# A change to a kernel

A Trainium2 kernel in raw Bass. Each change is traced through the code before it is run; then its result is given, and at the end why.

## The inputs

From the reference program:

~~~python
kernel_name = 'mk_xattn_ffn_d1_seqx_r8_b68cb5'
~~~

The reference program's inputs, by name, type and shape:

~~~text
x: float32 [8, 256, 128]
ctx_1024: float32 [8, 256, 128]
L0_xattn_W_Q: float32 [128, 128]
L0_xattn_W_K: float32 [128, 128]
L0_xattn_W_V: float32 [128, 128]
L0_xattn_W_O: float32 [128, 128]
L0_ffn_Wr: float32 [128, 8]
L0_ffn_br: float32 [8]
L0_ffn_W1: float32 [8, 128, 256]
L0_ffn_b1: float32 [8, 256]
L0_ffn_W2: float32 [8, 256, 128]
L0_ffn_b2: float32 [8, 128]
~~~

## The kernel

This version passes the check below. Parts that the changes do not touch are left out, as marked.

~~~python
from contextlib import ExitStack
import concourse.bass as bass
from concourse import mybir
F32 = mybir.dt.float32
F32R = mybir.dt.float32r
U32 = mybir.dt.uint32
ALU = mybir.AluOpType
ACT = mybir.ActivationFunctionType
AX = mybir.AxisListType
P = 128
EPS = 1e-5
def build(nc, x, ctx_t, w_attn, wr, br, w1, b1_t, w2, b2, out):
    B, S, D = x.shape
    H, DH = 8, D // 8
    E, HID = w1.shape[0], w1.shape[2]
    TT = S // P
    HC = HID // P
    PAIRS = H // 2
    UNITS = TT * TT
    HQ = H * P
    BANK = 512
    SCALE = float(DH) ** -0.5
    assert D == P and S == 256 and UNITS == 4
    with ExitStack() as stack:
        def sb(name, shape, dt=F32):
            return stack.enter_context(nc.sbuf_tensor(name, shape, dt))
        def ps(name, shape, dt=F32):
            return stack.enter_context(nc.psum_tensor(name, shape, dt))
        def sem(name):
            return stack.enter_context(nc.semaphore(name))
        ident = sb("ident", [P, P])
# ... lines 32 to 34 left out
        w_qkvo = sb("w_qkvo", [P, 4, D])
        w1_sb = sb("w1_sb", [P, E, HID])
        w1_hi = sb("w1_hi", [P, E, HID], F32R)
        w1_lo = sb("w1_lo", [P, E, HID], F32R)
# ... lines 39 to 46 left out
        ctxT_in = sb("ctxT_in", [P, S])
# ... lines 48 to 52 left out
        xn = sb("xn", [P, TT, D])
        xnT = sb("xnT", [P, S])
        q_parts = sb("q_parts", [P, 2, S], F32R)
        k_parts = sb("k_parts", [P, 2, S], F32R)
        k_stack = sb("k_stack", [P, PAIRS, S], F32R)
        q_stack = sb("q_stack", [P, PAIRS, 2, S], F32R)
        v_pad = sb("v_pad", [P, TT, H, 32])
        q_scratch = nc.dram_tensor("q_scratch", (P, 2, S), F32, kind="Internal").ap()
        k_scratch = nc.dram_tensor("k_scratch", (2, P, 2, S), F32, kind="Internal").ap()
# ... lines 62 to 76 left out
        x1n = sb("x1n", [P, TT, D])
        x1T_hi = sb("x1T_hi", [P, S], F32R)
        x1T_lo = sb("x1T_lo", [P, S], F32R)
        logits = sb("logits", [P, TT, E])
# ... lines 81 to 91 left out
        gates = sb("gates", [P, TT, E])
        gatesT = sb("gatesT", [E, S])
        hT = sb("hT", [P, 2, HC, S])
        acc = sb("acc", [P, TT, D])
        y_out = sb("y_out", [P, TT, D])
# ... lines 97 to 99 left out
        misc_ps = ps("misc_ps", [P, BANK])
        wq_in, w1_in, w2_in, small_in = sem("wq_in"), sem("w1_in"), sem("w2_in"), sem("small_in")
        x_ln_in, x_res_in, ctx_in = sem("x_ln_in"), sem("x_res_in"), sem("ctx_in")
        zeroed, ident_made, pool_made = sem("zeroed"), sem("ident_made"), sem("pool_made")
        neg_ident_made, v_zeroed, stacks_free = sem("neg_ident_made"), sem("v_zeroed"), sem("stacks_free")
        w1_hi_made, w1_lo_made, wr_hi_made, wr_lo_made = (
            sem("w1_hi_made"), sem("w1_lo_made"), sem("wr_hi_made"), sem("wr_lo_made"))
        ln1_step, ln1_var_made, ln1_rstd_made, xn_made = (
            sem("ln1_step"), sem("ln1_var_made"), sem("ln1_rstd_made"), sem("xn_made"))
        xnT_done, xnT_taken = sem("xnT_done"), sem("xnT_taken")
        q_done, q_hi_made, q_lo_made, q_spilled = (
            sem("q_done"), sem("q_hi_made"), sem("q_lo_made"), sem("q_spilled"))
        k_done, k_hi_made, k_lo_made, k_spilled = (
            sem("k_done"), sem("k_hi_made"), sem("k_lo_made"), sem("k_spilled"))
        k_spilled2, k_stack_in, q_stack_in = sem("k_spilled2"), sem("k_stack_in"), sem("q_stack_in")
        v_done, v_taken = sem("v_done"), sem("v_taken")
# ... lines 116 to 120 left out
        av_done, heads_taken, wo_done, x1_made = (
            sem("av_done"), sem("heads_taken"), sem("wo_done"), sem("x1_made"))
        ln2_step, ln2_var_made, ln2_rstd_made, x1n_made = (
            sem("ln2_step"), sem("ln2_var_made"), sem("ln2_rstd_made"), sem("x1n_made"))
        x1T_done, x1T_hi_made, x1T_lo_made = sem("x1T_done"), sem("x1T_hi_made"), sem("x1T_lo_made")
        router_done, logits_made, router_step, rel_made, rel_exp_made, gates_made = (
            sem("router_done"), sem("logits_made"), sem("router_step"), sem("rel_made"),
            sem("rel_exp_made"), sem("gates_made"))
        gatesT_done, gatesT_taken, b2_done, b2_added = (
            sem("gatesT_done"), sem("gatesT_taken"), sem("b2_done"), sem("b2_added"))
        h_done, relu_made, y_done, gated, stored = (
            sem("h_done"), sem("relu_made"), sem("y_done"), sem("gated"), sem("stored"))
        ROUTER_STEPS = 9
        B2_AFTER = 2
        def wait(eng, semaphore, n):
            if not (isinstance(n, int) and n <= 0):
                eng.wait_ge(semaphore, n)
        def pipeline(eng, step):
            step(0, True, True, False, False)
            step(1, True, True, True, False)
            with eng.Fori(2, B - 1) as i:
                step(i, True, True, True, True)
            step(B - 1, True, False, True, True)
            step(B, False, False, True, True)
            step(B + 1, False, False, False, True)
        OLD = 3
        SLOTS = E
        def expert_up_at(slot, new, old):
            if slot < OLD:
                return (2, E - OLD + slot) if old else None
            return (1, slot - OLD) if new else None
        def expert_down_at(slot, new, old):
            if slot <= OLD:
                return (2, E - OLD - 1 + slot) if old else None
            return (1, slot - OLD - 1) if new else None
        block = stack.enter_context(nc.Block())
        @block.sync
        def _(sp):
# ... lines 159 to 181 left out
            def restack_q(b):
                sp.wait_ge(q_hi_made, b + 1)
                sp.wait_ge(q_lo_made, b + 1)
                sp.dma_start(q_scratch, q_parts[:].bitcast(F32)).then_inc(q_spilled, 16)
                sp.wait_ge(q_spilled, 16 * (b + 1))
                to_stack(lambda copy: q_scratch, lambda row, odd: q_stack[row:row + 32, :, odd, :], q_stack_in)
# ... lines 188 to 190 left out
            def step(i, attend, prepare, new, old):
# ... lines 192 to 194 left out
                    load_residual(i)
                if prepare:
                    restack_k(i + 1)
                if old:
                    store(i - 2)
                if prepare:
                    restack_q(i + 1)
            sp.dma_start(x_ln[:], x[0].rearrange("(t p) d -> p t d", p=P)).then_inc(x_ln_in, 16)
            sp.dma_start(w_qkvo[:], w_attn).then_inc(wq_in, 16)
            sp.dma_start(ctxT_in[:], ctx_t[0]).then_inc(ctx_in, 16)
            sp.dma_start(wr_sb[:], wr).then_inc(small_in, 16)
            sp.dma_start(br_sb[:], br.unsqueeze(0).to_broadcast([P, E])).then_inc(small_in, 16)
            sp.dma_start(b1_sb[:], b1_t).then_inc(small_in, 16)
            sp.dma_start(b2_sb[:], b2).then_inc(small_in, 16)
            sp.dma_start(w1_sb[:], w1.rearrange("e d h -> d e h")).then_inc(w1_in, 16)
            sp.dma_start(w2_sb[:], w2.rearrange("e (c p) d -> p (e c) d", p=P)).then_inc(w2_in, 16)
            restack_k(0)
            restack_q(0)
            pipeline(sp, step)
            sp.wait_ge(stored, 16 * (B + 1))
        @block.tensor
        def _(pe):
            def transpose_xn(b, new):
                pe.wait_ge(xn_made, b + 1)
                if new:
                    pe.wait_ge(logits_made, b - 1)
                else:
                    pe.wait_ge(k_hi_made, b + 1)
                    pe.wait_ge(k_lo_made, b + 1)
                for t in range(TT):
                    mm = nc.tensor.transpose(misc_ps[:, t * P:(t + 1) * P], xn[:, t, :], ident[:])
                mm.then_inc(xnT_done, 1)
            def project_q(b):
                pe.wait_ge(xnT_taken, b + 1)
                nc.tensor.matmul(misc_ps[:, 0:S], w_qkvo[:, 0, :], xnT[:], start=True, stop=True).then_inc(q_done, 1)
            def project_k(b, new):
                pe.wait_ge(ctx_in, 16 * (b + 1))
                if new:
                    pe.wait_ge(x1_made, b - 1)
                elif b > 0:
                    pe.wait_ge(v_taken, b)
                nc.tensor.matmul(misc_ps[:, 0:S], w_qkvo[:, 1, :], ctxT_in[:], start=True, stop=True).then_inc(k_done, 1)
            def project_v(b):
                for t in range(TT):
                    mm = nc.tensor.matmul(misc_ps[:, S + t * P:S + (t + 1) * P], ctxT_in[:, t * P:(t + 1) * P],
                                          w_qkvo[:, 2, :], start=True, stop=True)
                mm.then_inc(v_done, 1)
            def scores(b, u):
                n, kt, qt = UNITS * b + u, u // TT, u % TT
                if u == 0:
# ... lines 245 to 253 left out
            def subtract_max(b, u):
                pe.wait_ge(max_made, UNITS * b + u + 1)
                m4 = shift_m[:, u % 2, :].unsqueeze(1).to_broadcast([P, BANK // P, P])
                for half in range(2):
                    mm = nc.tensor.matmul(score_ps[:, u % 2, half * BANK:(half + 1) * BANK], neg_ident[:], m4,
                                          start=False, stop=True, skip_group_check=True)
                    if u == UNITS - 2 and half == 0:
                        mm.then_inc(stacks_free, 16)
                mm.then_inc(shifted, 1)
# ... lines 263 to 281 left out
            def project_out(b, attend):
                pe.wait_ge(heads_taken, b + 1)
                if attend:
                    pe.wait_ge(v_taken, b + 2)
                for t in range(TT):
                    mm = nc.tensor.matmul(misc_ps[:, t * P:(t + 1) * P], headsT[:, t * P:(t + 1) * P],
                                          w_qkvo[:, 3, :], start=True, stop=True)
                mm.then_inc(wo_done, 1)
            def transpose_x1n(b, prepare):
                pe.wait_ge(x1n_made, b + 1)
                if prepare:
                    pe.wait_ge(k_hi_made, b + 3)
                    pe.wait_ge(k_lo_made, b + 3)
                for t in range(TT):
                    mm = nc.tensor.transpose(misc_ps[:, t * P:(t + 1) * P], x1n[:, t, :], ident[:])
                mm.then_inc(x1T_done, 1)
            def route(b):
                pe.wait_ge(x1T_hi_made, b + 1)
                pe.wait_ge(x1T_lo_made, b + 1)
                if isinstance(b, int) and b == 0:
                    pe.wait_ge(wr_hi_made, 1)
                    pe.wait_ge(wr_lo_made, 1)
                for t in range(TT):
                    for n, (xt, w) in enumerate(((x1T_lo, wr_hi), (x1T_hi, wr_lo), (x1T_hi, wr_hi))):
                        mm = nc.tensor.matmul(misc_ps[:, t * E:(t + 1) * E], xt[:, t * P:(t + 1) * P], w[:],
                                              start=(n == 0), stop=(n == 2))
                mm.then_inc(router_done, 1)
            def transpose_gates(b, prepare):
                pe.wait_ge(gates_made, b + 1)
                if prepare:
                    pe.wait_ge(xnT_taken, b + 3)
                for t in range(TT):
                    mm = nc.tensor.transpose(misc_ps[0:E, S + t * P:S + (t + 1) * P], gates[:, t, :], ident[:])
                mm.then_inc(gatesT_done, 1)
            def gated_b2(b, prepare):
                pe.wait_ge(gatesT_taken, b + 1)
                if prepare:
                    pe.wait_ge(q_hi_made, b + 3)
                    pe.wait_ge(q_lo_made, b + 3)
                for t in range(TT):
                    mm = nc.tensor.matmul(misc_ps[:, t * P:(t + 1) * P], gatesT[:, t * P:(t + 1) * P], b2_sb[:],
                                          start=True, stop=True)
                mm.then_inc(b2_done, 1)
            def expert_up(b, e):
                n = E * b + e
                if e == 0:
                    pe.wait_ge(x1T_hi_made, b + 1)
                    pe.wait_ge(x1T_lo_made, b + 1)
                if e == 0 and isinstance(b, int) and b == 0:
                    pe.wait_ge(w1_hi_made, 1)
                    pe.wait_ge(w1_lo_made, 1)
                wait(pe, relu_made, n)
                for c in range(HC):
                    for k, (w, xt) in enumerate(((w1_lo, x1T_hi), (w1_hi, x1T_lo), (w1_hi, x1T_hi))):
                        mm = nc.tensor.matmul(h_ps[:, c * S:(c + 1) * S], w[:, e, c * P:(c + 1) * P], xt[:],
                                              start=(k == 0), stop=(k == 2))
                mm.then_inc(h_done, 1)
            def expert_down(b, e):
                n = E * b + e
                pe.wait_ge(relu_made, n + 1)
                wait(pe, gated, n - 1)
                for t in range(TT):
                    for c in range(HC):
                        mm = nc.tensor.matmul(y_ps[:, e % 2, t * D:(t + 1) * D], hT[:, e % 2, c, t * P:(t + 1) * P],
                                              w2_sb[:, e * HC + c, :], start=(c == 0), stop=(c == HC - 1))
                mm.then_inc(y_done, 1)
            def step(i, attend, prepare, new, old):
                for slot in range(SLOTS):
                    if up := expert_up_at(slot, new, old):
                        expert_up(i - up[0], up[1])
                    if down := expert_down_at(slot, new, old):
                        expert_down(i - down[0], down[1])
                    if slot == 0:
                        if attend:
                            scores(i, 0)
                            scores(i, 1)
                        if new:
                            project_out(i - 1, attend)
                    if slot == 1:
                        if attend:
                            subtract_max(i, 0)
                        if prepare:
                            project_k(i + 1, new)
                        if attend:
                            subtract_max(i, 1)
                    if slot == 2:
                        if new:
                            transpose_x1n(i - 1, prepare)
                        if attend:
                            scores(i, 2)
                            scores(i, 3)
                    if slot == 3:
                        if new:
                            route(i - 1)
                        if attend:
                            subtract_max(i, 2)
                    if slot == 4:
                        if attend:
                            subtract_max(i, 3)
                        if prepare:
                            transpose_xn(i + 1, new)
                    if slot == 5:
                        if new:
                            transpose_gates(i - 1, prepare)
                        if prepare:
                            project_q(i + 1)
                    if slot == 6 and new:
                        gated_b2(i - 1, prepare)
                    if slot == 7 and attend:
                        attend_values(i, prepare, new)
            pe.wait_ge(ident_made, 1)
            pe.wait_ge(wq_in, 16)
            project_k(0, False)
            transpose_xn(0, False)
            project_q(0)
            pe.wait_ge(q_hi_made, 1)
            pe.wait_ge(q_lo_made, 1)
            project_v(0)
            pe.wait_ge(neg_ident_made, 1)
            pe.wait_ge(w2_in, 16)
            pe.wait_ge(small_in, 64)
            pipeline(pe, step)
        @block.scalar
        def _(act):
            def take(dst, src, done, b, made):
                act.wait_ge(done, b + 1)
                nc.scalar.activation(dst, src, ACT.Copy).then_inc(made, 1)
            def take_xnT(b):
                wait(act, q_done, b)
                take(xnT[:], misc_ps[:, 0:S], xnT_done, b, xnT_taken)
            def take_q_hi(b):
                wait(act, q_spilled, 16 * b)
                take(q_parts[:, 0, :], misc_ps[:, 0:S], q_done, b, q_hi_made)
            def take_k_hi(b):
                wait(act, k_spilled, 16 * b)
                take(k_parts[:, 0, :], misc_ps[:, 0:S], k_done, b, k_hi_made)
            def take_v(b):
                wait(act, av_done, b)
                if isinstance(b, int) and b == 0:
                    act.wait_ge(v_zeroed, 1)
                dst = v_pad[:].rearrange("p k (j o) (a d) -> p (k j) (o a) d", o=2, d=DH)[:, :, 0:4:3, :]
                take(dst, misc_ps[:, S:2 * S].rearrange("p (n o d) -> p n o d", o=2, d=DH), v_done, b, v_taken)
            def exponentiate(b, u):
                n = UNITS * b + u
                act.wait_ge(shifted, n + 1)
                if u == 0:
                    wait(act, attn0_made, b)
                else:
                    wait(act, attn_made, (UNITS - 1) * (b - 1) + u)
                nc.scalar.activation(e_sb[:, u, :], score_ps[:, u % 2, :], ACT.Exp, scale=SCALE).then_inc(exp_made, 1)
            def invert_sum(b, u):
                n = UNITS * b + u
                act.wait_ge(sum_made, n + 1)
                nc.scalar.activation(log_sum[:, u, :], e_sum[:, u, :], ACT.Ln).then_inc(log_made, 1)
                act.wait_ge(log_made, n + 1)
                nc.scalar.activation(e_rcp[:, u, :], log_sum[:, u, :], ACT.Exp, scale=-1.0).then_inc(rcp_made, 1)
            def take_heads(b):
                wait(act, wo_done, b)
                take(headsT[:], misc_ps[:, 0:S], av_done, b, heads_taken)
            def take_x1T_hi(b):
                wait(act, h_done, E * b)
                take(x1T_hi[:], misc_ps[:, 0:S], x1T_done, b, x1T_hi_made)
            def router_exp(b):
                act.wait_ge(rel_made, b + 1)
                nc.scalar.activation(rel_exp[:], rel[:], ACT.Exp).then_inc(rel_exp_made, 1)
            def take_gatesT(b, prepare):
                wait(act, b2_done, b)
                if prepare:
                    act.wait_ge(q_done, b + 3)
                take(gatesT[:], misc_ps[0:E, S:2 * S], gatesT_done, b, gatesT_taken)
            def relu(b, e):
                n = E * b + e
                act.wait_ge(h_done, n + 1)
                wait(act, y_done, n - 1)
                for c in range(HC):
                    op = nc.scalar.activation(hT[:, e % 2, c, :], h_ps[:, c * S:(c + 1) * S], ACT.Relu,
                                              bias=b1_sb[:, e * HC + c:e * HC + c + 1])
                op.then_inc(relu_made, 1)
            def step(i, attend, prepare, new, old):
                for slot in range(SLOTS):
                    if up := expert_up_at(slot, new, old):
                        relu(i - up[0], up[1])
                    if slot == 1:
                        if attend:
                            exponentiate(i, 0)
                        if prepare:
                            take_k_hi(i + 1)
                    if slot == 2:
                        if new:
                            take_x1T_hi(i - 1)
                        if attend:
                            exponentiate(i, 1)
                    if slot == 3 and attend:
                        invert_sum(i, 0)
                        exponentiate(i, 2)
                    if slot == 4:
                        if attend:
                            invert_sum(i, 1)
                        if new:
                            router_exp(i - 1)
                        if attend:
                            exponentiate(i, 3)
                        if prepare:
                            take_xnT(i + 1)
                    if slot == 5:
                        if new:
                            take_gatesT(i - 1, prepare)
                        if prepare:
                            take_q_hi(i + 1)
                        if attend:
                            invert_sum(i, 2)
                    if slot == 6 and attend:
                        invert_sum(i, 3)
                    if slot == 7:
                        if attend:
                            take_heads(i)
                        if prepare:
                            take_v(i + 1)
            nc.scalar.preload_act_table_set("natural_log_exp_and_others")
            act.wait_ge(small_in, 64)
            take_k_hi(0)
            take_xnT(0)
            take_q_hi(0)
            take_v(0)
            pipeline(act, step)
        @block.vector
        def _(dve):
# ... lines 509 to 534 left out
            def ln1_begin(b):
                dve.wait_ge(x_ln_in, 16 * (b + 1))
                norm_stats(x_ln, ln1_stats, ln1_step)
# ... lines 538 to 543 left out
            def ln2_end(b):
                dve.wait_ge(ln2_rstd_made, b + 1)
                wait(dve, x1T_done, b)
                for t in range(TT):
                    op = nc.vector.tensor_scalar(x1n[:, t, :], x1[:, t, :], ln2_mv[:, t, 0:1], ln2_rstd[:, t:t + 1],
                                                 ALU.subtract, ALU.mult)
                op.then_inc(x1n_made, 1)
            def low_part(dst, hi, hi_made, b, made):
                dve.wait_ge(hi_made, b + 1)
                nc.vector.tensor_tensor(dst, misc_ps[:, 0:S], hi.bitcast(F32), ALU.subtract).then_inc(made, 1)
            def q_lo(b):
                low_part(q_parts[:, 1, :], q_parts[:, 0, :], q_hi_made, b, q_lo_made)
            def k_lo(b):
                low_part(k_parts[:, 1, :], k_parts[:, 0, :], k_hi_made, b, k_lo_made)
            def x1T_low(b):
                wait(dve, h_done, E * b)
                low_part(x1T_lo[:], x1T_hi[:], x1T_hi_made, b, x1T_lo_made)
            def head_max(b, u):
                dve.wait_ge(scores_done, UNITS * b + u + 1)
                nc.vector.tensor_reduce(shift_m[:, u % 2, :], score_ps[:, u % 2, :].rearrange("p (h q) -> p q h", h=H),
                                        AX.X, ALU.max).then_inc(max_made, 1)
# ... lines 565 to 572 left out
                                        ALU.mult).then_inc(attn_made, 1)
            def take_logits(b):
                dve.wait_ge(router_done, b + 1)
                nc.vector.tensor_tensor(logits[:], misc_ps[:, 0:TT * E].rearrange("p (t e) -> p t e", e=E),
                                        br_sb[:].unsqueeze(1).to_broadcast([P, TT, E]), ALU.add).then_inc(logits_made, 1)
            def choose_experts(b):
                at = ROUTER_STEPS * b
# ... lines 580 to 626 left out
            def add_b2(b):
                dve.wait_ge(b2_done, b + 1)
                dve.wait_ge(gated, E * b + B2_AFTER + 1)
                nc.vector.tensor_tensor(acc[:].rearrange("p t d -> p (t d)"), misc_ps[:, 0:S],
                                        acc[:].rearrange("p t d -> p (t d)"), ALU.add).then_inc(b2_added, 1)
            def step(i, attend, prepare, new, old):
                f, g = i - 1, i - 2
                if attend:
                    head_max(i, 0)
                if prepare:
                    ln1_begin(i + 1)
                if new:
                    add_residual(f)
                norm_vars(i + 1 if prepare else None, f if new else None)
                if attend:
                    head_max(i, 1)
                if old:
                    add_expert(g, 4)
                if prepare:
                    k_lo(i + 1)
                if new:
                    ln2_end(f)
                if old:
                    add_expert(g, 5)
                if new:
                    x1T_low(f)
                if attend:
                    head_max(i, 2)
                if old:
                    add_expert(g, 6)
                if attend:
                    head_max(i, 3)
                if new:
                    take_logits(f)
                    dve.wait_ge(logits_made, f + 1)
                if old:
                    add_expert(g, 7)
                if new:
# ... lines 665 to 667 left out
                if new:
                    make_gates(f)
                    add_expert(f, 0)
                if prepare:
                    q_lo(i + 1)
                if new:
                    add_expert(f, 1)
                if attend:
                    normalize(i, 2)
                if new:
                    add_expert(f, 2)
                    add_b2(f)
                if attend:
                    normalize(i, 3)
                if new:
                    add_expert(f, 3)
            ln1_begin(0)
            norm_vars(0, None)
            nc.vector.memset(q_stack[:].bitcast(F32), 0.0).then_inc(stacks_free, 16)
            nc.vector.memset(v_pad[:], 0.0).then_inc(v_zeroed, 1)
            nc.vector.memset(y_out[:], 0.0).then_inc(stored, 16)
            dve.wait_ge(ident_made, 1)
            nc.vector.tensor_scalar(neg_ident[:], ident[:], -1.0, None, ALU.mult).then_inc(neg_ident_made, 1)
            k_lo(0)
            q_lo(0)
            dve.wait_ge(small_in, 64)
            nc.vector.tensor_copy(wr_hi[:], wr_sb[:]).then_inc(wr_hi_made, 1)
            dve.wait_ge(wr_hi_made, 1)
            nc.vector.tensor_tensor(wr_lo[:], wr_sb[:], wr_hi[:].bitcast(F32), ALU.subtract).then_inc(wr_lo_made, 1)
            dve.wait_ge(w1_in, 16)
            nc.vector.tensor_copy(w1_hi[:], w1_sb[:]).then_inc(w1_hi_made, 1)
            dve.wait_ge(pool_made, 1)
            pipeline(dve, step)
        @block.gpsimd
        def _(pool):
            def rstd(b, var, var_made, dst, made):
                pool.wait_ge(var_made, b + 1)
                nc.gpsimd.tensor_tensor(dst[:], var[:], neg_half[:], ALU.pow).then_inc(made, 1)
            def ln1_end(b):
                pool.wait_ge(ln1_var_made, b + 1)
# ... lines 708 to 726 left out
            def normalize(b, u):
                kt, qt = u // TT, u % TT
                pool.wait_ge(rcp_made, UNITS * b + u + 1)
                wait(pool, av_done, b)
                nc.gpsimd.tensor_tensor(attn[:, kt, :, qt * P:(qt + 1) * P],
                                        e_sb[:, u, :].rearrange("p (h q) -> p h q", h=H),
                                        e_rcp[:, u, :].unsqueeze(1).to_broadcast([P, H, P]),
                                        ALU.mult).then_inc(attn0_made, 1)
# ... lines 735 to 751 left out
            for e in range(E):
                op = nc.gpsimd.memset(iota8[:, e:e + 1], float(e))
            op.then_inc(pool_made, 1)
            pool.wait_ge(w1_hi_made, 1)
            nc.gpsimd.tensor_tensor(w1_lo[:], w1_sb[:], w1_hi[:].bitcast(F32), ALU.subtract).then_inc(w1_lo_made, 1)
            pipeline(pool, step)
def kernel(x, ctx_1024, L0_xattn_W_Q, L0_xattn_W_K, L0_xattn_W_V, L0_xattn_W_O, L0_ffn_Wr, L0_ffn_br,
           L0_ffn_W1, L0_ffn_b1, L0_ffn_W2, L0_ffn_b2):
# ... lines 760 to 762 left out
    E, HID = L0_ffn_b1.shape
# ... lines 764 to 777 left out
    for name, a in given.items():
        a = np.ascontiguousarray(a)
        arrays[f"in_{name}"] = a
        args.append(nc.dram_tensor(f"in_{name}", a.shape, mybir.dt.from_np(a.dtype), kind="ExternalInput").ap())
    shape = tuple(np.asarray(x).shape)
    args.append(nc.dram_tensor("out_y", shape, F32, kind="ExternalOutput").ap())
# ... lines 784 to 787 left out
~~~

## The check

Each version is built for the chip and then run in the instruction-level simulator with its race detector on. The run must end, and the outputs must be finite and agree with the reference within bounds. A version can fail by a data race, a semaphore race, a deadlock, NaN or inf, wrong values, a read of memory that it has not written, or a refusal by the build. The simulator fills memory that was never written with NaN and refuses most reads of bytes that still belong to an earlier tile.

## Change 1, to the kernel above

~~~diff
--- before.py
+++ after.py
@@ -131,7 +131,7 @@
         h_done, relu_made, y_done, gated, stored = (
             sem("h_done"), sem("relu_made"), sem("y_done"), sem("gated"), sem("stored"))
         ROUTER_STEPS = 9
-        B2_AFTER = 2
+        B2_AFTER = 1
         def wait(eng, semaphore, n):
             if not (isinstance(n, int) and n <= 0):
                 eng.wait_ge(semaphore, n)
@@ -195,10 +195,9 @@
                     load_residual(i)
                 if prepare:
                     restack_k(i + 1)
+                    restack_q(i + 1)
                 if old:
                     store(i - 2)
-                if prepare:
-                    restack_q(i + 1)
             sp.dma_start(x_ln[:], x[0].rearrange("(t p) d -> p t d", p=P)).then_inc(x_ln_in, 16)
             sp.dma_start(w_qkvo[:], w_attn).then_inc(wq_in, 16)
             sp.dma_start(ctxT_in[:], ctx_t[0]).then_inc(ctx_in, 16)
@@ -206,34 +205,37 @@
             sp.dma_start(br_sb[:], br.unsqueeze(0).to_broadcast([P, E])).then_inc(small_in, 16)
             sp.dma_start(b1_sb[:], b1_t).then_inc(small_in, 16)
             sp.dma_start(b2_sb[:], b2).then_inc(small_in, 16)
+            restack_k(0)
+            restack_q(0)
             sp.dma_start(w1_sb[:], w1.rearrange("e d h -> d e h")).then_inc(w1_in, 16)
             sp.dma_start(w2_sb[:], w2.rearrange("e (c p) d -> p (e c) d", p=P)).then_inc(w2_in, 16)
-            restack_k(0)
-            restack_q(0)
             pipeline(sp, step)
             sp.wait_ge(stored, 16 * (B + 1))
         @block.tensor
         def _(pe):
-            def transpose_xn(b, new):
-                pe.wait_ge(xn_made, b + 1)
-                if new:
-                    pe.wait_ge(logits_made, b - 1)
-                else:
-                    pe.wait_ge(k_hi_made, b + 1)
-                    pe.wait_ge(k_lo_made, b + 1)
-                for t in range(TT):
-                    mm = nc.tensor.transpose(misc_ps[:, t * P:(t + 1) * P], xn[:, t, :], ident[:])
-                mm.then_inc(xnT_done, 1)
+            def transpose_tokens(b1, b2):
+                if b1 is not None:
+                    pe.wait_ge(xn_made, b1 + 1)
+                    pe.wait_ge(k_hi_made, b1 + 1)
+                    pe.wait_ge(k_lo_made, b1 + 1)
+                if b2 is not None:
+                    pe.wait_ge(x1n_made, b2 + 1)
+                if b1 is not None:
+                    for t in range(TT):
+                        mm = nc.tensor.transpose(misc_ps[:, t * P:(t + 1) * P], xn[:, t, :], ident[:])
+                    mm.then_inc(xnT_done, 1)
+                if b2 is not None:
+                    for t in range(TT):
+                        mm = nc.tensor.transpose(misc_ps[:, S + t * P:S + (t + 1) * P], x1n[:, t, :], ident[:])
+                    mm.then_inc(x1T_done, 1)
             def project_q(b):
                 pe.wait_ge(xnT_taken, b + 1)
                 nc.tensor.matmul(misc_ps[:, 0:S], w_qkvo[:, 0, :], xnT[:], start=True, stop=True).then_inc(q_done, 1)
-            def project_k(b, new):
+            def project_k(b):
                 pe.wait_ge(ctx_in, 16 * (b + 1))
-                if new:
-                    pe.wait_ge(x1_made, b - 1)
-                elif b > 0:
-                    pe.wait_ge(v_taken, b)
-                nc.tensor.matmul(misc_ps[:, 0:S], w_qkvo[:, 1, :], ctxT_in[:], start=True, stop=True).then_inc(k_done, 1)
+                wait(pe, v_taken, b)
+                wait(pe, heads_taken, b - 1)
+                nc.tensor.matmul(misc_ps[:, S:2 * S], w_qkvo[:, 1, :], ctxT_in[:], start=True, stop=True).then_inc(k_done, 1)
             def project_v(b):
                 for t in range(TT):
                     mm = nc.tensor.matmul(misc_ps[:, S + t * P:S + (t + 1) * P], ctxT_in[:, t * P:(t + 1) * P],
@@ -287,37 +289,33 @@
                     mm = nc.tensor.matmul(misc_ps[:, t * P:(t + 1) * P], headsT[:, t * P:(t + 1) * P],
                                           w_qkvo[:, 3, :], start=True, stop=True)
                 mm.then_inc(wo_done, 1)
-            def transpose_x1n(b, prepare):
-                pe.wait_ge(x1n_made, b + 1)
-                if prepare:
-                    pe.wait_ge(k_hi_made, b + 3)
-                    pe.wait_ge(k_lo_made, b + 3)
-                for t in range(TT):
-                    mm = nc.tensor.transpose(misc_ps[:, t * P:(t + 1) * P], x1n[:, t, :], ident[:])
-                mm.then_inc(x1T_done, 1)
             def route(b):
-                pe.wait_ge(x1T_hi_made, b + 1)
-                pe.wait_ge(x1T_lo_made, b + 1)
                 if isinstance(b, int) and b == 0:
                     pe.wait_ge(wr_hi_made, 1)
                     pe.wait_ge(wr_lo_made, 1)
                 for t in range(TT):
                     for n, (xt, w) in enumerate(((x1T_lo, wr_hi), (x1T_hi, wr_lo), (x1T_hi, wr_hi))):
-                        mm = nc.tensor.matmul(misc_ps[:, t * E:(t + 1) * E], xt[:, t * P:(t + 1) * P], w[:],
+                        mm = nc.tensor.matmul(misc_ps[:, S + t * E:S + (t + 1) * E], xt[:, t * P:(t + 1) * P], w[:],
                                               start=(n == 0), stop=(n == 2))
                 mm.then_inc(router_done, 1)
+            def project_q_and_route(b1, b2):
+                if b2 is not None:
+                    pe.wait_ge(x1T_hi_made, b2 + 1)
+                    pe.wait_ge(x1T_lo_made, b2 + 1)
+                if b1 is not None:
+                    project_q(b1)
+                if b2 is not None:
+                    route(b2)
             def transpose_gates(b, prepare):
                 pe.wait_ge(gates_made, b + 1)
                 if prepare:
-                    pe.wait_ge(xnT_taken, b + 3)
-                for t in range(TT):
-                    mm = nc.tensor.transpose(misc_ps[0:E, S + t * P:S + (t + 1) * P], gates[:, t, :], ident[:])
-                mm.then_inc(gatesT_done, 1)
-            def gated_b2(b, prepare):
-                pe.wait_ge(gatesT_taken, b + 1)
-                if prepare:
                     pe.wait_ge(q_hi_made, b + 3)
                     pe.wait_ge(q_lo_made, b + 3)
+                for t in range(TT):
+                    mm = nc.tensor.transpose(misc_ps[0:E, t * P:(t + 1) * P], gates[:, t, :], ident[:])
+                mm.then_inc(gatesT_done, 1)
+            def gated_b2(b):
+                pe.wait_ge(gatesT_taken, b + 1)
                 for t in range(TT):
                     mm = nc.tensor.matmul(misc_ps[:, t * P:(t + 1) * P], gatesT[:, t * P:(t + 1) * P], b2_sb[:],
                                           start=True, stop=True)
@@ -328,8 +326,8 @@
                     pe.wait_ge(x1T_hi_made, b + 1)
                     pe.wait_ge(x1T_lo_made, b + 1)
                 if e == 0 and isinstance(b, int) and b == 0:
-                    pe.wait_ge(w1_hi_made, 1)
-                    pe.wait_ge(w1_lo_made, 1)
+                    pe.wait_ge(w1_hi_made, 2)
+                    pe.wait_ge(w1_lo_made, 2)
                 wait(pe, relu_made, n)
                 for c in range(HC):
                     for k, (w, xt) in enumerate(((w1_lo, x1T_hi), (w1_hi, x1T_lo), (w1_hi, x1T_hi))):
@@ -338,6 +336,8 @@
                 mm.then_inc(h_done, 1)
             def expert_down(b, e):
                 n = E * b + e
+                if e == 0 and isinstance(b, int) and b == 0:
+                    pe.wait_ge(w2_in, 16)
                 pe.wait_ge(relu_made, n + 1)
                 wait(pe, gated, n - 1)
                 for t in range(TT):
@@ -345,60 +345,62 @@
                         mm = nc.tensor.matmul(y_ps[:, e % 2, t * D:(t + 1) * D], hT[:, e % 2, c, t * P:(t + 1) * P],
                                               w2_sb[:, e * HC + c, :], start=(c == 0), stop=(c == HC - 1))
                 mm.then_inc(y_done, 1)
+            def experts(i, slot, new, old):
+                if up := expert_up_at(slot, new, old):
+                    expert_up(i - up[0], up[1])
+                if down := expert_down_at(slot, new, old):
+                    expert_down(i - down[0], down[1])
             def step(i, attend, prepare, new, old):
-                for slot in range(SLOTS):
-                    if up := expert_up_at(slot, new, old):
-                        expert_up(i - up[0], up[1])
-                    if down := expert_down_at(slot, new, old):
-                        expert_down(i - down[0], down[1])
-                    if slot == 0:
-                        if attend:
-                            scores(i, 0)
-                            scores(i, 1)
-                        if new:
-                            project_out(i - 1, attend)
-                    if slot == 1:
-                        if attend:
-                            subtract_max(i, 0)
-                        if prepare:
-                            project_k(i + 1, new)
-                        if attend:
-                            subtract_max(i, 1)
-                    if slot == 2:
-                        if new:
-                            transpose_x1n(i - 1, prepare)
-                        if attend:
-                            scores(i, 2)
-                            scores(i, 3)
-                    if slot == 3:
-                        if new:
-                            route(i - 1)
-                        if attend:
-                            subtract_max(i, 2)
-                    if slot == 4:
-                        if attend:
-                            subtract_max(i, 3)
-                        if prepare:
-                            transpose_xn(i + 1, new)
-                    if slot == 5:
-                        if new:
-                            transpose_gates(i - 1, prepare)
-                        if prepare:
-                            project_q(i + 1)
-                    if slot == 6 and new:
-                        gated_b2(i - 1, prepare)
-                    if slot == 7 and attend:
-                        attend_values(i, prepare, new)
+                f = i - 1 if new else None
+                coming = i + 1 if prepare else None
+                if attend:
+                    subtract_max(i, 0)
+                experts(i, 0, new, old)
+                if prepare:
+                    project_k(i + 1)
+                if new:
+                    project_out(f, attend)
+                if attend:
+                    scores(i, 2)
+                    subtract_max(i, 1)
+                experts(i, 1, new, old)
+                if attend:
+                    scores(i, 3)
+                    subtract_max(i, 2)
+                experts(i, 2, new, old)
+                if prepare or new:
+                    transpose_tokens(coming, f)
+                if attend:
+                    subtract_max(i, 3)
+                if down := expert_down_at(3, new, old):
+                    expert_down(i - down[0], down[1])
+                project_q_and_route(coming, f)
+                if up := expert_up_at(3, new, old):
+                    expert_up(i - up[0], up[1])
+                experts(i, 4, new, old)
+                experts(i, 5, new, old)
+                if new:
+                    transpose_gates(f, prepare)
+                experts(i, 6, new, old)
+                if new:
+                    gated_b2(f)
+                experts(i, 7, new, old)
+                if prepare:
+                    scores(i + 1, 0)
+                    scores(i + 1, 1)
+                if attend:
+                    attend_values(i, prepare, new)
             pe.wait_ge(ident_made, 1)
             pe.wait_ge(wq_in, 16)
-            project_k(0, False)
-            transpose_xn(0, False)
+            project_k(0)
+            transpose_tokens(0, None)
             project_q(0)
             pe.wait_ge(q_hi_made, 1)
             pe.wait_ge(q_lo_made, 1)
             project_v(0)
+            scores(0, 0)
+            scores(0, 1)
             pe.wait_ge(neg_ident_made, 1)
-            pe.wait_ge(w2_in, 16)
             pe.wait_ge(small_in, 64)
             pipeline(pe, step)
         @block.scalar
@@ -406,15 +408,21 @@
             def take(dst, src, done, b, made):
                 act.wait_ge(done, b + 1)
                 nc.scalar.activation(dst, src, ACT.Copy).then_inc(made, 1)
-            def take_xnT(b):
+            def take_xnT(b, new):
+                if new:
+                    act.wait_ge(x1T_done, b - 1)
                 wait(act, q_done, b)
                 take(xnT[:], misc_ps[:, 0:S], xnT_done, b, xnT_taken)
-            def take_q_hi(b):
+            def take_q_hi(b, new):
+                if new:
+                    act.wait_ge(router_done, b - 1)
                 wait(act, q_spilled, 16 * b)
                 take(q_parts[:, 0, :], misc_ps[:, 0:S], q_done, b, q_hi_made)
-            def take_k_hi(b):
+            def take_k_hi(b, new):
+                if new:
+                    act.wait_ge(wo_done, b - 1)
                 wait(act, k_spilled, 16 * b)
-                take(k_parts[:, 0, :], misc_ps[:, 0:S], k_done, b, k_hi_made)
+                take(k_parts[:, 0, :], misc_ps[:, S:2 * S], k_done, b, k_hi_made)
             def take_v(b):
                 wait(act, av_done, b)
                 if isinstance(b, int) and b == 0:
@@ -440,15 +448,13 @@
                 take(headsT[:], misc_ps[:, 0:S], av_done, b, heads_taken)
             def take_x1T_hi(b):
                 wait(act, h_done, E * b)
-                take(x1T_hi[:], misc_ps[:, 0:S], x1T_done, b, x1T_hi_made)
+                take(x1T_hi[:], misc_ps[:, S:2 * S], x1T_done, b, x1T_hi_made)
             def router_exp(b):
                 act.wait_ge(rel_made, b + 1)
                 nc.scalar.activation(rel_exp[:], rel[:], ACT.Exp).then_inc(rel_exp_made, 1)
-            def take_gatesT(b, prepare):
+            def take_gatesT(b):
                 wait(act, b2_done, b)
-                if prepare:
-                    act.wait_ge(q_done, b + 3)
-                take(gatesT[:], misc_ps[0:E, S:2 * S], gatesT_done, b, gatesT_taken)
+                take(gatesT[:], misc_ps[0:E, 0:S], gatesT_done, b, gatesT_taken)
             def relu(b, e):
                 n = E * b + e
                 act.wait_ge(h_done, n + 1)
@@ -457,52 +463,62 @@
                     op = nc.scalar.activation(hT[:, e % 2, c, :], h_ps[:, c * S:(c + 1) * S], ACT.Relu,
                                               bias=b1_sb[:, e * HC + c:e * HC + c + 1])
                 op.then_inc(relu_made, 1)
+            def relu_at(i, slot, new, old):
+                if up := expert_up_at(slot, new, old):
+                    relu(i - up[0], up[1])
             def step(i, attend, prepare, new, old):
-                for slot in range(SLOTS):
-                    if up := expert_up_at(slot, new, old):
-                        relu(i - up[0], up[1])
-                    if slot == 1:
-                        if attend:
-                            exponentiate(i, 0)
-                        if prepare:
-                            take_k_hi(i + 1)
-                    if slot == 2:
-                        if new:
-                            take_x1T_hi(i - 1)
-                        if attend:
-                            exponentiate(i, 1)
-                    if slot == 3 and attend:
-                        invert_sum(i, 0)
-                        exponentiate(i, 2)
-                    if slot == 4:
-                        if attend:
-                            invert_sum(i, 1)
-                        if new:
-                            router_exp(i - 1)
-                        if attend:
-                            exponentiate(i, 3)
-                        if prepare:
-                            take_xnT(i + 1)
-                    if slot == 5:
-                        if new:
-                            take_gatesT(i - 1, prepare)
-                        if prepare:
-                            take_q_hi(i + 1)
-                        if attend:
-                            invert_sum(i, 2)
-                    if slot == 6 and attend:
-                        invert_sum(i, 3)
-                    if slot == 7:
-                        if attend:
-                            take_heads(i)
-                        if prepare:
-                            take_v(i + 1)
+                if attend:
+                    exponentiate(i, 0)
+                relu_at(i, 0, new, old)
+                if prepare:
+                    take_k_hi(i + 1, new)
+                if attend:
+                    exponentiate(i, 1)
+                relu_at(i, 1, new, old)
+                if attend:
+                    exponentiate(i, 2)
+                relu_at(i, 2, new, old)
+                if prepare:
+                    take_xnT(i + 1, new)
+                if new:
+                    take_x1T_hi(i - 1)
+                if attend:
+                    exponentiate(i, 3)
+                    invert_sum(i, 0)
+                if prepare:
+                    take_q_hi(i + 1, new)
+                relu_at(i, 3, new, old)
+                if attend:
+                    invert_sum(i, 1)
+                relu_at(i, 4, new, old)
+                if new:
+                    router_exp(i - 1)
+                if attend:
+                    invert_sum(i, 2)
+                relu_at(i, 5, new, old)
+                if new:
+                    take_gatesT(i - 1)
+                relu_at(i, 6, new, old)
+                if attend:
+                    invert_sum(i, 3)
+                relu_at(i, 7, new, old)
+                if attend:
+                    take_heads(i)
+                if prepare:
+                    take_v(i + 1)
+                if attend and prepare and not new:
+                    split_w1()
+            def split_w1():
+                act.wait_ge(w1_in, 16)
+                for half in range(0, E, E // 2):
+                    nc.scalar.activation(w1_hi[:, half:half + E // 2, :], w1_sb[:, half:half + E // 2, :],
+                                         ACT.Copy).then_inc(w1_hi_made, 1)
             nc.scalar.preload_act_table_set("natural_log_exp_and_others")
+            take_k_hi(0, False)
+            take_xnT(0, False)
+            take_q_hi(0, False)
+            take_v(0)
             act.wait_ge(small_in, 64)
-            take_k_hi(0)
-            take_xnT(0)
-            take_q_hi(0)
-            take_v(0)
             pipeline(act, step)
         @block.vector
         def _(dve):
@@ -548,16 +564,16 @@
                     op = nc.vector.tensor_scalar(x1n[:, t, :], x1[:, t, :], ln2_mv[:, t, 0:1], ln2_rstd[:, t:t + 1],
                                                  ALU.subtract, ALU.mult)
                 op.then_inc(x1n_made, 1)
-            def low_part(dst, hi, hi_made, b, made):
+            def low_part(dst, half, hi, hi_made, b, made):
                 dve.wait_ge(hi_made, b + 1)
-                nc.vector.tensor_tensor(dst, misc_ps[:, 0:S], hi.bitcast(F32), ALU.subtract).then_inc(made, 1)
+                nc.vector.tensor_tensor(dst, misc_ps[:, half * S:(half + 1) * S], hi.bitcast(F32), ALU.subtract).then_inc(made, 1)
             def q_lo(b):
-                low_part(q_parts[:, 1, :], q_parts[:, 0, :], q_hi_made, b, q_lo_made)
+                low_part(q_parts[:, 1, :], 0, q_parts[:, 0, :], q_hi_made, b, q_lo_made)
             def k_lo(b):
-                low_part(k_parts[:, 1, :], k_parts[:, 0, :], k_hi_made, b, k_lo_made)
+                low_part(k_parts[:, 1, :], 1, k_parts[:, 0, :], k_hi_made, b, k_lo_made)
             def x1T_low(b):
                 wait(dve, h_done, E * b)
-                low_part(x1T_lo[:], x1T_hi[:], x1T_hi_made, b, x1T_lo_made)
+                low_part(x1T_lo[:], 1, x1T_hi[:], x1T_hi_made, b, x1T_lo_made)
             def head_max(b, u):
                 dve.wait_ge(scores_done, UNITS * b + u + 1)
                 nc.vector.tensor_reduce(shift_m[:, u % 2, :], score_ps[:, u % 2, :].rearrange("p (h q) -> p q h", h=H),
@@ -573,7 +589,7 @@
                                         ALU.mult).then_inc(attn_made, 1)
             def take_logits(b):
                 dve.wait_ge(router_done, b + 1)
-                nc.vector.tensor_tensor(logits[:], misc_ps[:, 0:TT * E].rearrange("p (t e) -> p t e", e=E),
+                nc.vector.tensor_tensor(logits[:], misc_ps[:, S:S + TT * E].rearrange("p (t e) -> p t e", e=E),
                                         br_sb[:].unsqueeze(1).to_broadcast([P, TT, E]), ALU.add).then_inc(logits_made, 1)
             def choose_experts(b):
                 at = ROUTER_STEPS * b
@@ -632,32 +648,33 @@
             def step(i, attend, prepare, new, old):
                 f, g = i - 1, i - 2
                 if attend:
-                    head_max(i, 0)
+                    head_max(i, 1)
                 if prepare:
                     ln1_begin(i + 1)
                 if new:
                     add_residual(f)
                 norm_vars(i + 1 if prepare else None, f if new else None)
-                if attend:
-                    head_max(i, 1)
                 if old:
                     add_expert(g, 4)
+                if attend:
+                    head_max(i, 2)
                 if prepare:
                     k_lo(i + 1)
                 if new:
                     ln2_end(f)
                 if old:
                     add_expert(g, 5)
+                if attend:
+                    head_max(i, 3)
                 if new:
                     x1T_low(f)
-                if attend:
-                    head_max(i, 2)
                 if old:
                     add_expert(g, 6)
-                if attend:
-                    head_max(i, 3)
                 if new:
                     take_logits(f)
+                if prepare:
+                    q_lo(i + 1)
+                if new:
                     dve.wait_ge(logits_made, f + 1)
                 if old:
                     add_expert(g, 7)
@@ -668,35 +685,42 @@
                 if new:
                     make_gates(f)
                     add_expert(f, 0)
-                if prepare:
-                    q_lo(i + 1)
+                if attend:
+                    normalize(i, 2)
                 if new:
                     add_expert(f, 1)
-                if attend:
-                    normalize(i, 2)
+                    add_b2(f)
+                if attend:
+                    normalize(i, 3)
                 if new:
                     add_expert(f, 2)
-                    add_b2(f)
-                if attend:
-                    normalize(i, 3)
+                if prepare:
+                    head_max(i + 1, 0)
                 if new:
                     add_expert(f, 3)
+                if attend and prepare and not new:
+                    split_w1()
+            def split_w1():
+                for half in range(2):
+                    dve.wait_ge(w1_hi_made, half + 1)
+                    part = slice(half * E // 2, (half + 1) * E // 2)
+                    nc.vector.tensor_tensor(w1_lo[:, part, :], w1_sb[:, part, :], w1_hi[:, part, :].bitcast(F32),
+                                            ALU.subtract).then_inc(w1_lo_made, 1)
+            nc.vector.memset(q_stack[:].bitcast(F32), 0.0).then_inc(stacks_free, 16)
             ln1_begin(0)
             norm_vars(0, None)
-            nc.vector.memset(q_stack[:].bitcast(F32), 0.0).then_inc(stacks_free, 16)
-            nc.vector.memset(v_pad[:], 0.0).then_inc(v_zeroed, 1)
-            nc.vector.memset(y_out[:], 0.0).then_inc(stored, 16)
             dve.wait_ge(ident_made, 1)
             nc.vector.tensor_scalar(neg_ident[:], ident[:], -1.0, None, ALU.mult).then_inc(neg_ident_made, 1)
             k_lo(0)
+            nc.vector.memset(v_pad[:], 0.0).then_inc(v_zeroed, 1)
             q_lo(0)
+            nc.vector.memset(y_out[:], 0.0).then_inc(stored, 16)
             dve.wait_ge(small_in, 64)
             nc.vector.tensor_copy(wr_hi[:], wr_sb[:]).then_inc(wr_hi_made, 1)
             dve.wait_ge(wr_hi_made, 1)
             nc.vector.tensor_tensor(wr_lo[:], wr_sb[:], wr_hi[:].bitcast(F32), ALU.subtract).then_inc(wr_lo_made, 1)
-            dve.wait_ge(w1_in, 16)
-            nc.vector.tensor_copy(w1_hi[:], w1_sb[:]).then_inc(w1_hi_made, 1)
             dve.wait_ge(pool_made, 1)
+            head_max(0, 0)
             pipeline(dve, step)
         @block.gpsimd
         def _(pool):
@@ -752,8 +776,6 @@
             for e in range(E):
                 op = nc.gpsimd.memset(iota8[:, e:e + 1], float(e))
             op.then_inc(pool_made, 1)
-            pool.wait_ge(w1_hi_made, 1)
-            nc.gpsimd.tensor_tensor(w1_lo[:], w1_sb[:], w1_hi[:].bitcast(F32), ALU.subtract).then_inc(w1_lo_made, 1)
             pipeline(pool, step)
 def kernel(x, ctx_1024, L0_xattn_W_Q, L0_xattn_W_K, L0_xattn_W_V, L0_xattn_W_O, L0_ffn_Wr, L0_ffn_br,
            L0_ffn_W1, L0_ffn_b1, L0_ffn_W2, L0_ffn_b2):
~~~

### Trace

1. The diff, in order.
 - `B2_AFTER` goes 2 to 1.
 - SP: `restack_q(i + 1)` moves before `store(i - 2)`; the prelude restacks move before the w1/w2 loads.
 - PE: `transpose_tokens` merges two transposes (xn to misc_ps 0:S, x1n to S:2S). `project_k` writes S:2S with waits on v_taken and heads_taken. `route` writes from S. `project_q_and_route` is new. Gates transpose uses 0:S. w1 waits become 2, and the w2 wait moves into `expert_down`. Scores 0 and 1 move one step earlier.
 - ACT: three takes gain waits (x1T_done, router_done, wo_done), k and x1T are read at S:2S, gatesT at 0:S, and the order changes. `split_w1` appears on ACT and DVE.
 - DVE: `low_part` gets a half, `head_max(i+1,0)` moves to the step before, q_lo and add_b2 move, and the memsets are reordered.
 - Pool: the w1_lo work goes.

2. misc_ps is one bank, so both halves count together. By the Trainium skill's PSUM page, a PE write with an ACT or DVE access in the same bank and quadrant collides, whatever the columns. Each PE write needs all earlier readers finished.

3. `project_k(i+1)`, middle step i=3: it waits v_taken>=4 (take_v(3)) and heads_taken>=3 (take_heads(2)). Those are the ACT readers after `attend_values(2)`. `project_out(2)` follows at once in 0:S; could ACT be reading k by then? `take_k_hi(4, True)` waits `wo_done >= 3`, which project_out(2) raises, and k_lo follows k_hi_made. At i=0, new is false and there is no project_out. At i=1, b=2: wo_done>=1, heads_taken>=1. Both are reachable.

4. `transpose_tokens(4, 2)` waits xn_made>=5, k_hi_made and k_lo_made>=5, x1n_made>=3. Was `add_residual(2)` a reader that may still run? x1n comes from the statistics of x1, so x1n_made>=3 follows it. With b1 None (i=B-1, B), x1n_made alone suffices, since no k was made. At i=0 the k waits suffice. Readers: take_xnT(4) waits x1T_done>=3, so it starts after both transposes; take_x1T_hi follows on ACT, then x1T_low.

5. `project_q_and_route(4, 2)` waits x1T_hi_made and x1T_lo_made>=3 before either matmul, and xnT_taken>=5. All three readers are closed. Route follows project_q without a wait; take_q_hi(4) waits router_done>=3 and take_logits(2) waits router_done>=3, so neither reads beside a write. Matmuls complete in order on PE, so router_done covers q.

6. `transpose_gates(2)`: gates_made>=3 follows take_logits, and q_hi_made and q_lo_made>=5 close the q readers. gated_b2 waits gatesT_taken>=3. Next is attend_values, whose waits are left out; its predecessors on this bank (b2, or q when new is false) are as in the previous order.

7. Two readers at once: take_k_hi on ACT may overlap add_residual on DVE, and take_q_hi may overlap take_logits. Both pairs are reads of different halves of one bank. The skill says the chip collides on reads against reads as well. No data is changed by either, so no data-race order is lost, yet a checker that models read-read bank conflicts would object. This remains the chief doubt.

8. score_ps and shift_m. scores(i+1,0) overwrites slot 0 after exponentiate(i,2); the exact wait line is left out. head_max(i+1,0) writes shift_m[0], last read by subtract_max(i,2); PE issued that before scores(i+1,0), whose scores_done DVE awaits. head_max(i,2) likewise follows scores(i,2), which is after subtract_max(i,0). head_max(i,3) follows scores(i,3), after subtract_max(i,1).

9. `stacks_free` is raised at the first matmul of subtract_max(i,2). Does scores(i,3) still precede it? Yes: `scores(i, 3)` then `subtract_max(i, 2)`. q_scratch reuse: q_hi_made(i+1) comes after project_q(i+1), which PE issues after scores(i,0) has awaited the q stack. k_scratch is protected the same way by project_k(i+1).

10. Cycle search, middle step.
 - PE: sub0, up5, down4, k, out, scores2 (exp0), sub1 (max1), up6, down5, scores3 (exp1), sub2, up7, down6, transposes, sub3, down7, q/route, up(f,0).
 - ACT: exp0, relu5, k_hi (wo), exp1, relu6, exp2, relu7, xnT, x1T, exp3, invert 0, q_hi, relu(f,0).
 - DVE: max1, residual, add4, max2, k_lo, ln2_end, add5, max3, x1T_low, add6, logits, q_lo, add7.
 - Each wait points back: down6 needs gated 8g+5 (add4); down7 needs 8g+6 (add5); sub3 needs max3, before x1T_low.
 - Pool's order is left out: if it normalized unit 0 before ln1_end there would be a cycle through take_xnT. No printed line shows that.

11. Second half: transpose_gates follows slot 5 on PE. DVE needs router_exp, which ACT issues after relu(f,1), fed by slot 4. take_gatesT follows relu(f,2), fed by slot 5. down(f,2) needs gated 8f+1 (add 0). add_b2 waits `E * b + B2_AFTER + 1` = 8f+2, met by add 0 and add 1 just before it. down(f,3) needs 8f+2. scores(i+1,0) needs the stacks from SP, whose restack no longer sits behind store. add_expert(g,7)'s y_out reuse needs the previous step's store, already issued.

12. Prelude: k(0) at S:2S, k_hi and k_lo, transpose, xnT_taken, q, q_hi and q_lo, then project_v. v_zeroed now comes after k_lo and before q_lo, while take_v(0) needs v_done, later than q_lo. SP sends x, w_qkvo, ctx and the small loads before restack_k(0). memset q_stack comes first on DVE, so stacks_free reaches 16. head_max(0,0) runs before the pipeline, and sub(0,0) waits on it.

13. w1: step 0 alone has attend, prepare and not new, so ACT writes two halves of 4 experts (w1_hi_made 1, 2). DVE waits half+1 and raises w1_lo_made to 2. expert_up(0,0) in step 1 waits 2 and 2. `split_w1` is bound before pipeline is called. The output is F32R on a legal engine. expert_down(0,0) has w2_in. No other w1_lo user existed on Pool.

14. Last trips: i=B has prepare and attend false; project_out waits heads_taken>=B only, transpose_tokens(None, B-1) waits x1n_made>=B, and route runs. i=B+1 calls `project_q_and_route(None, None)`, which does nothing. down(g,7) at slot 3 is still issued explicitly.

15. Weighing: every PE write to misc_ps is closed. The riskiest new access is project_out beside the unread k half, closed by `act.wait_ge(wo_done, b - 1)`. The residual risks are read-read bank overlap and the unseen Pool order. The forecast is that the version passes.

Verdict before the run: it passes the check (chance of passing: 73 in 100).

### Result

The version failed with a data race.

~~~text
PsumBankConflict: PSUM bank conflict (core 0): DVE READ(misc_ps) and the earlier Activation READ(misc_ps) both use PSUM bank 7, partitions 0-31, and nothing orders them: the earlier instruction is Activation instruction #25 and engine DVE is only synchronized with Activation instructions through #23.
Prior Instruction I-1102 : ACT Activation wait:S[k_done]>=3 out=[dt.float32r@k_parts_set:[[512, 128], [1, 256]]] in=[dt.float32@misc_ps_set+256:[[512, 128], [1, 256]], 0, 1, 0] func=ActivationFunctionType.Copy  update:S[k_hi_made]++1
Current Instruction I-1499 : DVE TensorTensor wait:S[x_res_in]>=16 out=[dt.float32@x1_set:[[256, 128], [1, 256]]] in=[dt.float32@misc_ps_set:[[512, 128], [1, 256]], dt.float32@x_res_set:[[256, 128], [1, 256]]] op=AluOpType.add  update:S[x1_made]++1
~~~

## Trying a fix

Step 7 found this: Activation #25, k_done>=3, is `take_k_hi(2, True)`; the DVE READ is `add_residual(0)`, both on bank 7 after wo_done>=1. ACT must wait for x1_made instead, and `take_q_hi` for logits_made, since router_done leaves the same gap beside `take_logits`.

~~~diff
--- before.py
+++ after.py
@@ -416,10 +416,10 @@
             def take_q_hi(b, new):
                 if new:
-                    act.wait_ge(router_done, b - 1)
+                    act.wait_ge(logits_made, b - 1)
                 wait(act, q_spilled, 16 * b)
                 take(q_parts[:, 0, :], misc_ps[:, 0:S], q_done, b, q_hi_made)
             def take_k_hi(b, new):
                 if new:
-                    act.wait_ge(wo_done, b - 1)
+                    act.wait_ge(x1_made, b - 1)
                 wait(act, k_spilled, 16 * b)
                 take(k_parts[:, 0, :], misc_ps[:, S:2 * S], k_done, b, k_hi_made)
~~~

Batch b-2 raises each new semaphore to b-1, after DVE has itself awaited wo_done or router_done, so the PE writes stay covered. DVE reaches `add_residual` and `take_logits` needing only ACT work placed before the two takes, so no cycle appears in the printed order. The left-out waits of `attend_values` and the Pool order could still hide a second fault; a pass is the likelier outcome. Chance of passing: 82 in 100.

The patched version passed the check.

The run confirms that the named reads are now ordered with no deadlock; the patched version was not run on a chip. The `x1_made` wait cures the reported fault. The `logits_made` wait was not tested alone. Restoring the `x1_made` wait in `project_k` alone would not serve: PE now issues `project_k(i + 1)` before `project_out(f, attend)`, whose `wo_done` `add_residual(f)` appears to need, so PE would wait for its own later work and the kernel would deadlock. That `add_residual` waits on `wo_done` is a likely guess at left-out lines, which the cause and forecast state flatly.

## Why change 1 failed

The rule that decides the case is in the Trainium skill's PSUM page: ScalarE and VectorE may not use one bank and quadrant together, even to read different columns.

In the passing kernel `project_k` waited `pe.wait_ge(x1_made, b - 1)`, so `k_done` already implied that the residual read was over, and `transpose_xn` held back the q read by `logits_made` in the same way. The change removed both waits.

A chip can be harmed: the skill page measures ScalarE read with VectorE read as `PSUM_COLLISION`, mostly with wrong data, when the accesses overlap.

The trace in hindsight. Step 7 found the exact pairs and then discounted them: "No data is changed by either, so no data-race order is lost". That contradicts the skill page cited in the same step, which says that colliding reads mostly get wrong data, and the run counted the PSUM bank conflict as a data race.

Step 3 asked only whether ACT could read beside a PE write, and closed on `wo_done >= 3`. That settles the write and leaves the two readers unordered. Step 5 made the same slip with `router_done`. Step 15 named `project_out` beside the unread k half as the riskiest access, which `act.wait_ge(wo_done, b - 1)` does close, and still forecast a pass with read-read overlap listed as a residual risk.

The removed `pe.wait_ge(x1_made, b - 1)` in `project_k` and `pe.wait_ge(logits_made, b - 1)` in `transpose_xn` showed what had kept the readers apart. The patched version puts both orders back, as waits on ACT.

To carry over. When two results are packed into halves of one PSUM bank and one PE semaphore releases both an ACT and a DVE reader, check that something orders the two reads with each other. For each removed PE wait on a DVE result, ask which later ACT read it also held back.
